# A change to a kernel

A Trainium2 kernel in raw Bass. Each change is traced through the code before it is run; then its result is given, and at the end why.

## The inputs

From the reference program:

~~~python
kernel_name = 'mk_macaron_d1_jaxref_r4_b155b3'
~~~

The reference program's inputs, by name, type and shape:

~~~text
L0_attn_x: float32 [4, 2048, 256]
L0_attn_Wq: float32 [256, 256]
L0_attn_Wk: float32 [256, 256]
L0_attn_Wv: float32 [256, 256]
L0_attn_Wr: float32 [256, 64]
L0_attn_Wo: float32 [256, 256]
L0_ffn_gate_w: float32 [8, 256]
L0_ffn_w1: float32 [8, 256, 256]
L0_ffn_w2: float32 [8, 256, 256]
~~~

## The kernel

This version passes the check below. Parts that the changes do not touch are left out, as marked.

~~~python
import concourse.bass as bass
from concourse import mybir
from contextlib import ExitStack
import numpy as np
F32 = mybir.dt.float32
BF16 = mybir.dt.bfloat16
I32 = mybir.dt.int32
ALU = mybir.AluOpType
ACT = mybir.ActivationFunctionType
AX = mybir.AxisListType
P = 128
D = 256
DK = D // P
# ... lines 14 to 34 left out
def build_ffn(nc, name, src, dst, residual, gate_w, w1, w2, table):
    N = src.shape[0]
    T = N // P
    NE, F, _ = w1.shape
    FK = F // P
    CAP = -(-N // NE)
    J = CAP // P
    SLOT_LO = 32
    SLOT_HI = CAP // SLOT_LO
    ROW = table.shape[1]
    GT = 4
    G = T // GT
    XB = 6
    SB = 3
# ... lines 49 to 54 left out
    NOT_CHOSEN = -8.0
# ... lines 56 to 58 left out
    with ExitStack() as ctx:
        def sb(n, shape, dt=F32):
            return ctx.enter_context(nc.sbuf_tensor(f"{name}_{n}", shape, dt))
        def sem(n):
            return ctx.enter_context(nc.semaphore(f"{name}_{n}"))
        pair = [ctx.enter_context(nc.psum_tensor(f"{name}_pair{i}", [P, 2, 512], F32)) for i in range(2)]
# ... lines 65 to 69 left out
        before = sb("before", [P, P], BF16)
# ... lines 71 to 75 left out
        part = sb("part", [P, 1])
# ... lines 77 to 86 left out
        shift = [sb(f"shift{q}", [P, GT]) for q in range(SB)]
        logitG = sb("logitG", [P, GT * P])
        prob = sb("prob", [P, NE, T])
# ... lines 90 to 112 left out
        def pairs(tile, at, n):
# ... lines 114 to 122 left out
        rows = [words(xn, q * J * ROW, J * ROW, J) for q in range(2)]
# ... lines 124 to 190 left out
        with nc.Block() as block:
            @block.sync
            def _(sp):
# ... lines 194 to 218 left out
                if residual:
                    sp.dma_start(dst, src).then_inc(residual_copied, 16)
# ... lines 221 to 235 left out
            def _(pool):
# ... lines 237 to 241 left out
                pool.tensor_copy(part[:, :], part_i[:, :]).then_inc(consts_ready, 1)
# ... lines 243 to 292 left out
            def _(act):
# ... lines 294 to 299 left out
                def normalise(g):
                    act.wait_ge(rstd_ready, g + 1)
                    for t in range(1, GT):
                        last = act.activation(xnG[g][:, t, :], xin[g % XB][:, t, :], ACT.Identity,
                                              bias=shift[g % SB][:, t:t + 1], scale=rstd[g % SB][:, t:t + 1])
                    last.then_inc(xn_act, 1)
                def turn(g):
# ... lines 307 to 309 left out
                    act.activation(xnT[g % 2], pair[g % 2][:, :, :], ACT.Copy).then_inc(xnT_ready, 1)
# ... lines 311 to 322 left out
                act.activation(prob[:, :, :], work[:, :, :], ACT.Exp).then_inc(exped, 1)
# ... lines 324 to 328 left out
                def expert(e):
                    q = e % 2
                    ring = [pair[(3 * e + s) % 2] for s in range(3)]
# ... lines 332 to 354 left out
            def _(dve):
# ... lines 356 to 388 left out
                dve.tensor_tensor(work[:, :, :].rearrange("p e (g t) -> p e g t", t=GT),
                                  logit.rearrange("p t g e -> p e g t"),
                                  row_g.unsqueeze(1).to_broadcast([P, NE, G, GT]), ALU.subtract).then_inc(shifted, 1)
# ... lines 392 to 395 left out
                def compare(o):
# ... lines 397 to 400 left out
                    if o < NE - 1:
                        last = dve.tensor_tensor(ahead[:, o, o + 1:, :], over_e(prob[:, o, :], NE - 1 - o),
                                                 prob[:, o + 1:, :], ALU.is_ge)
                    last.then_inc(ahead_ready, 1)
                def weigh(o):
# ... lines 406 to 409 left out
                    dve.tensor_tensor(part_sum[o % TH][:, :, :], ahead[:, o, :, :], over_e(prob[:, o, :]),
# ... lines 411 to 419 left out
                ch(dve.scalar_tensor_tensor(out=flat(order[:, :, :]), in0=bank[2][:, :], scalar=-1.0, in1=flat(prob[:, :, :]),
                                            op0=ALU.add, op1=ALU.add))
                dve.tensor_tensor(order[:, :, :], order[:, :, :], work[:, :, :], ALU.min).then_inc(order_ready, 1)
                dve.scalar_tensor_tensor(out=score[:, :, :].rearrange("p t e -> p e t"), in0=by_e(bank[3][:, :]),
                                         scalar=THRESHOLD, in1=prob[:, :, :], op0=ALU.is_lt,
# ... lines 425 to 428 left out
                for n in range(SEARCH):
                    step = -NOT_CHOSEN / 2 / 2 ** n
# ... lines 431 to 434 left out
                    ch(dve.tensor_scalar(got[:, :], bank[0][:, 0:1], float(CAP - N // 2), step, ALU.is_ge, ALU.mult))
                    ch.add(dve.scalar_tensor_tensor(out=cand[:, :], in0=got[:, :], scalar=step / 2, in1=low[:, :],
# ... lines 437 to 470 left out
                def picks(e):
# ... lines 472 to 474 left out
                    def of(a):
                        return a.rearrange("p (t i) -> p t i", i=2).unsqueeze(2).to_broadcast(shape)
                    digit = digits[:, :, :].unsqueeze(1).to_broadcast(shape)
# ... lines 478 to 480 left out
                def finish_picks(e):
                    q = e % 2
                    dve.tensor_scalar(pick_p[q], pick_p[q], part[:, 0:1], None, ALU.mult).then_inc(picks_ready, 1)
                def expert(e):
                    q = e % 2
                    dve.wait_ge(gathered[q], (e // 2 + 1) * 16 * J)
                    dve.tensor_scalar(slot_score[q][:, :], rows[q][:, :, D + e], 0.5, None, ALU.mult
# ... lines 488 to 509 left out
            def _(pe):
# ... lines 511 to 516 left out
                def turn(g):
# ... lines 518 to 521 left out
                    for t in range(GT):
                        for k in range(DK):
                            last = pe.transpose(pair[g % 2][:, k, t * P:(t + 1) * P], xnG[g][:, t, k * P:(k + 1) * P],
# ... lines 525 to 570 left out
                def expert(e):
                    q = e % 2
                    ring = [pair[(3 * e + s) % 2] for s in range(3)]
# ... lines 574 to 578 left out
                    for k in range(DK):
                        for f in range(FK):
                            pe.transpose(ring[0][:, 0, (k * FK + f) * P:(k * FK + f + 1) * P],
                                         w1_in[q][:, f, k * P:(k + 1) * P], ident[:, :])
                    for f in range(FK):
                        for k in range(DK):
                            last = pe.transpose(ring[0][:, 1, (f * DK + k) * P:(f * DK + k + 1) * P],
# ... lines 586 to 588 left out
                    for s in range(2):
                        free(1 + s)
                        for t in range(J // 2):
                            for k in range(DK):
                                last = pe.transpose(ring[1 + s][:, k, t * P:(t + 1) * P],
                                                    rows[q][:, s * (J // 2) + t, k * P:(k + 1) * P], ident[:, :])
# ... lines 595 to 620 left out
def build_attention(nc, x, Wq, Wk, Wv, Wr, Wo, q_parts, k_parts, B):
    N = x.shape[0]
    S = N // B
    TB = S // P
    T = N // P
    H, K = 16, Wr.shape[1] // 16
    HD = D // H
    NF = HD // 2
    HK = H * K
    VW = HD + 1
    EPS = 1e-8
    HALF_SCALE = HD ** -0.25
# ... lines 633 to 636 left out
    KQ = 6 * HD
    KS = KQ + 2
    Q_ROWS = [(0, 3, 0), (3, 2, 0), (5, 1, 0)]
    K_ROWS = [(0, 3, 0), (3, 2, 1), (5, 1, 2)]
    CH = 4
    HALF = P // 2
    NC = TB // CH
    HEADS = B * H
    G = 2
    GP = G * P
    PB = TB // G
    TP = T // G
    PHASES = [(0, 1), (2, 3)]
    LEAD = 5
    SHORT, LONG = 24, 40
    N_SHORT = 4
    TAIL = TP - 4
    NK = G * HK
    NH = G * H
    NEG = -1e30
    ROUND = 1.5 * 2.0 ** 23
    PI = float(np.pi)
    TWO_PI_HI = 6.28125
    TWO_PI_LO = 2.0 * PI - TWO_PI_HI
# ... lines 661 to 691 stand in the diff
    def width(u):
# ... lines 693 to 699 stand in the diff
        turns.append((at, SHORT if m < N_SHORT else LONG))
        at += turns[-1][1]
    posts, free = {}, 0
    for post in range(TAIL):
        done = max(u for u in end_of if block_of[u] < blocks_until(post))
        m = max(free, min(n for n, (start, size) in enumerate(turns) if start > done))
        posts[m], free = post, m + 1
    assert len(posts) == TAIL and max(posts) < len(turns)
    def new_of(m):
        return LEAD + m if LEAD + m < TP else None
    def fin_of(m):
        return LEAD + m - 1 if LEAD + m - 1 < TP else None
    with ExitStack() as ctx:
        def sb(n, shape, dt=F32):
            return ctx.enter_context(nc.sbuf_tensor(f"at_{n}", shape, dt))
        def sem(n):
            return ctx.enter_context(nc.semaphore(f"at_{n}"))
        ring = [ctx.enter_context(nc.psum_tensor(f"at_ring{i}", [P, 1024], F32)) for i in range(2)]
        mix = [ctx.enter_context(nc.psum_tensor(f"at_mix{i}", [P, 512], F32)) for i in range(2)]
        side = ctx.enter_context(nc.psum_tensor("at_side", [P, 1024], F32))
# ... lines 720 to 723 left out
        before = sb("before", [P, P])
# ... lines 725 to 735 left out
        eps_t = sb("eps_t", [P, 1])
# ... lines 737 to 739 left out
        prob = sb("prob", [P, T, HK])
# ... lines 741 to 762 left out
        prods = sb("prods", [P, 4, NF * NK])
        sums = sb("sums", [P, 4, NF * NH])
# ... lines 765 to 769 left out
        rot_a, rot_b, qkr, squares = (prods[:, n, :] for n in range(4))
        w_in = prods[:, 0, :].rearrange("p (k n) -> p k n", k=DK)
        qT = [sb(f"qT{q}", [KS, S], BF16) for q in range(2)]
        kT = [sb(f"kT{q}", [KS, S], BF16) for q in range(2)]
        val = [sb(f"val{q}", [P, TB, K, VW]) for q in range(2)]
        NE_BUF = 5
        BURST = 26
        ew = [sb(f"ew{n}", [P, 1024]) for n in range(NE_BUF)]
        mixed = sb("mixed", [P, CH, K, VW])
        summed = sb("summed", [P, CH, VW])
        recip = sb("recip", [P, CH])
        top = sb("top", [P, NP])
        ntop = sb("ntop", [P, NT])
        shift = sb("shift", [NT, 2, P], BF16)
        xres0 = sb("xres", [P, G, D])
        yout0 = sb("yout", [P, G, D])
        xres = [xres0[:, :, :], prods[:, 0, 0:G * D].rearrange("p (g d) -> p g d", g=G)]
        yout = [yout0[:, :, :], prods[:, 1, 0:G * D].rearrange("p (g d) -> p g d", g=G)]
        names = ("consts_ready pool_step dve_step act_step w_loaded w_scaled x_loaded var_ready rs_ready xn_ready xnT_ps "
# ... lines 789 to 791 left out
                 "s_ps exp_ready av_done u_taken val_ready o_ready max_ps max_taken "
                 "top_ready topT_ps shift_ready shift_loaded max_step "
# ... lines 794 to 797 left out
        qk_loaded = [sem(f"qk_loaded{q}") for q in range(2)]
        x_v = x.rearrange("(t g p) d -> t p g d", g=G, p=P)
        q_pair = q_parts.rearrange("(b h) (f e) a s -> b (h f) e a s", b=B, e=2)
        k_pair = k_parts.rearrange("(b h) (f e) a s -> b (h f) e a s", b=B, e=2)
        def of_head(a, i, turn=0):
            v = a.rearrange("p (b t) (h d) -> p b t h d", b=B, h=H)
            return v[:, (i // H + turn) % B, :, i % H, :]
        def values_of(i):
            return of_head(vo[:, :, :], i, 1)
        def outputs_of(i):
            return of_head(vo[:, :, :], i)
        def values_of_pair(t):
            return of_pair(vo[:, :, :], (t + PB) % TP)
# ... lines 811 to 814 left out
        PRIME_S, PRIME_U, PRIME_M, PRIME_E = 2, 2, 2, NE_BUF
        def schedule(lead, first_visit, unit, last_projections):
            for t in range(LEAD):
                lead(t, t - 1 if t else None)
            first_visit()
            for m, (start, size) in enumerate(turns):
                for at in range(min(size, U - start)):
# ... lines 822 to 828 stand in the diff
            return held["flag"]
        with nc.Block() as block:
            @block.sync
            def _(sp):
                sp.sem_inc(s["shift_loaded"], 32)
                for w, to in ((Wq, w_in[:, :, 0:D]), (Wk, w_in[:, :, D:2 * D]), (Wv, w_all[:, :, 2 * D:3 * D]),
                              (Wr, w_all[:, :, 3 * D:]), (Wo, wo[:, :, :])):
# ... lines 836 to 861 stand in the diff
                    if new is not None and new + 1 < TP:
                        sp.wait_ge(s["xn_ready"], new + 1)
                        sp.dma_start(xin[:, :, :], x_v[new + 1]).then_inc(s["x_loaded"], 16)
                def store_parts(fin):
                    if fin is not None:
                        sp.wait_ge(s["lo_ready"], fin + 1)
                        at = (fin % PB) * GP
                        for n, dst in enumerate((q_pair, k_pair)):
                            for e in range(2):
                                sp.dma_start(dst[fin // PB, :, e, :, at:at + GP], parts[:, 2 * e + n, :, :]).then_inc(s["part_stored"], 16)
                def lead(new, fin):
# ... lines 873 to 888 stand in the diff
                        load_residual(post, 0)
                    if at == (18 if short else 24):
                        store_parts(fin)
                    if at == 16 and post is not None:
                        store_output(post, 0)
                def load_residual(post, q):
                    if post > TAIL:
                        sp.wait_ge(s["post_summed"], post - 1)
                    elif post > 0:
                        sp.wait_ge(s["post_summed"], post)
# ... lines 899 to 913 left out
            def _(pool):
# ... lines 915 to 928 left out
                    ch(pool.memset(cos1[:, f, :], float(np.cos(freq[f]) - 1.0)))
                    ch(pool.memset(sin1[:, f, :], float(np.sin(freq[f]))))
                ch(pool.memset(half_pi[:, :], PI / 2))
                for q in range(2):
# ... lines 933 to 952 stand in the diff
                        pool.wait_ge(s["acc_ready"], t)
                    pp = of_pair(prob[:, :, :], t)
                    if t % PB == 0:
                        pool.tensor_tensor(acc[:, :], pp[:, 0, :], pp[:, 1, :], ALU.add).then_inc(s["acc_ready"], 1)
                        return
# ... lines 958 to 970 stand in the diff
            @block.scalar
            def _(act):
                act.wait_ge(s["w_loaded"], 16 * 5)
                act.wait_ge(s["consts_ready"], 1)
# ... lines 975 to 987 left out
                def weights(u):
                    w = width(u)
                    act.wait_ge(s["s_ps"], u + 1)
                    act.wait_ge(s["av_done"], u + 1)
                    act.activation(ew[u % NE_BUF][:, 0:w], ring[u % 2][:, 0:w], ACT.Exp).then_inc(s["exp_ready"], 1)
# ... lines 993 to 1054 left out
                def lead(new, fin):
                    (copy_turned, copy_v_logits, copy_outputs, softmax_exp, square, high_part, middle_part, low_part, trig,
                     copy_qk, next_rsqrt) = steps(new, fin)
                    for step in (copy_turned, copy_v_logits, copy_qk, softmax_exp, square, high_part, middle_part, low_part,
                                 next_rsqrt, trig):
                        step()
                SHORT_AT = (3, 6, None, 8, 9, 12, 15, 18, 16, 23, 20)
                LONG_AT = (4, 6, 10, 8, 16, 18, 20, 23, BURST + 2, BURST + 4, BURST + 3)
                def unit(u, at, short, new, fin, post):
                    where = SHORT_AT if short else LONG_AT
                    if at in where:
                        steps(new, fin, post)[where.index(at)]()
# ... lines 1067 to 1075 left out
            def _(dve):
# ... lines 1077 to 1091 left out
                def normalise(t):
                    dve.wait_ge(s["rs_ready"], t + 1)
                    dve.wait_ge(s["var_ready"], t + 1)
                    ch(dve.tensor_tensor(rs1[:, :], rs0[:, :], rs0[:, :], ALU.mult))
                    ch(dve.tensor_tensor(rs1[:, :], rs1[:, :], var[:, :], ALU.mult))
                    ch(dve.tensor_scalar(rs1[:, :], rs1[:, :], -0.5, 1.5, ALU.mult, ALU.add))
                    ch(dve.tensor_tensor(rs1[:, :], rs1[:, :], rs0[:, :], ALU.mult))
                    if t > 0:
                        dve.wait_ge(s["xnT_ps"], t)
                    for g in range(G):
                        last = dve.tensor_scalar(xn[:, g, :], xin[:, g, :], mv[:, g, 0:1], rs1[:, g:g + 1], ALU.subtract, ALU.mult)
                    last.then_inc(s["xn_ready"], 1)
                def shift_logits(t):
                    dve.wait_ge(s["vr_copied"], t * 2 + 1)
                    lv = logit[:, :].rearrange("p (n k) -> p n k", k=K)
                    ch(dve.tensor_reduce(small[:, :], lv, AX.X, ALU.max))
                    dve.tensor_tensor(lv, lv, small[:, :].unsqueeze(2).to_broadcast([P, NH, K]), ALU.subtract).then_inc(s["lg_shifted"], 1)
                def node_softmax(t):
                    dve.wait_ge(s["p_exped"], t + 1)
                    ev = lexp[:, :].rearrange("p (n k) -> p n k", k=K)
                    ch(dve.tensor_reduce(small[:, :], ev, AX.X, ALU.add))
                    ch(dve.reciprocal(small[:, :], small[:, :]))
                    dve.tensor_tensor(of_pair(prob[:, :, :], t).rearrange("p g (h k) -> p (g h) k", k=K), ev,
                                      small[:, :].unsqueeze(2).to_broadcast([P, NH, K]), ALU.mult).then_inc(s["p_ready"], 1)
                def probabilities(t):
                    return of_pair(prob[:, :, :], t).rearrange("p g n -> p (g n)")
                def positions(t):
# ... lines 1119 to 1126 left out
                    def turns(out, a, b):
                        n = b - a
                        return dve.tensor_tensor(out.rearrange("p (f n) -> p f n", f=n), freq_t[:, a:b, :].to_broadcast([P, n, NK]),
                                                 base_t[:, :].unsqueeze(1).to_broadcast([P, n, NK]), ALU.mult)
                    ch.add(turns(theta[:, 0:NR * NK], 0, NR))
                    ch(turns(angle[:, NR * NK:], NR, NF))
# ... lines 1133 to 1142 left out
                def node_products(t):
                    dve.wait_ge(s["trig_ready"], t + 1)
                    if t > 0:
                        dve.wait_ge(s["qkT_ps"], t)
                    for n, w in ((0, probabilities(t)), (2, g_t[:, :])):
# ... lines 1148 to 1157 stand in the diff
                    def each(a):
                        return a[:, :, :].unsqueeze(1).to_broadcast([P, 2, NF, NH])
                    later = by_f(sums[:, 2:4, :].rearrange("p c n -> p (c n)"))
                    ch.add(dve.tensor_tensor(by_f(cs_a), later, each(cos1), ALU.mult))
                    ch(dve.tensor_tensor(by_f(cs_b), later, each(sin1), ALU.mult))
                    ch(dve.tensor_tensor(cs_a, cs_a, sums[:, 0:2, :].rearrange("p c n -> p (c n)"), ALU.add))
# ... lines 1164 to 1170 left out
                def rotate(t):
# ... lines 1172 to 1174 left out
                    for out, w in ((rot_a, cosw), (rot_b, sinw)):
                        ch.add(dve.tensor_tensor(fours(out), fours(qk[t % 2][:, :, :].rearrange("p g c -> p (g c)")),
                                                 w.rearrange("p (g w) -> p g w", g=G).unsqueeze(2).to_broadcast([P, G, 4, P]), ALU.mult))
# ... lines 1178 to 1182 left out
                def largest_squares(t):
                    dve.wait_ge(s["squared"], t + 1)
                    ch(dve.tensor_reduce(sq_head[:, :], squares.rearrange("p (n f) -> p n f", f=NF), AX.X, ALU.add))
                    ch(dve.tensor_reduce(sq_tile[:, :], sq_head[:, :], AX.X, ALU.max))
                    dve.tensor_tensor(sq_max[:, :], sq_max[:, :], sq_tile[:, :], ALU.max).then_inc(s["sq_max_ready"], 1)
                def bound(t):
                    dve.wait_ge(s["sq_ps"], t + 1)
# ... lines 1190 to 1197 stand in the diff
                                      pp.unsqueeze(3).to_broadcast([P, CH, K, VW]), ALU.mult).then_inc(s["u_taken"], 1)
                    dve.wait_ge(s["u_taken"], n + 1 + PRIME_U)
                    ch(dve.tensor_reduce(summed[:, :, :], mixed[:, :, :, :].rearrange("p t k w -> p t w k"), AX.X, ALU.add))
                    ch(dve.reciprocal(recip[:, :], summed[:, :, HD]))
# ... lines 1202 to 1212 stand in the diff
                    else:
                        two = top[:, 0:n].rearrange("p (t n) -> p t n", n=2)
                        dve.tensor_tensor(ntop[:, 0:nt], two[:, :, 0], two[:, :, 1], ALU.max).then_inc(s["max_step"], 1)
                    dve.wait_ge(s["max_step"], v * 2 + 1)
                    dve.tensor_scalar(ntop[:, 0:nt], ntop[:, 0:nt], -1.0, None, ALU.mult).then_inc(s["top_ready"], 1)
                    dve.wait_ge(s["topT_ps"], v + 1)
                    dve.wait_ge(s["shift_loaded"], v * 32 + 32)
                    dve.tensor_copy(shift[0:nt, 0, :], ring[0][0:nt, 0:P]).then_inc(s["max_step"], 1)
                    dve.wait_ge(s["max_step"], v * 2 + 2)
                    dve.tensor_tensor(shift[0:nt, 1, :], ring[0][0:nt, 0:P], shift[0:nt, 0, :], ALU.subtract).then_inc(s["shift_ready"], 1)
# ... lines 1223 to 1229 left out
                def find_maxima(v):
                    with dve.If(scores_bounded(dve, v, held) < 1):
                        maxima(v)
                    with dve.Else():
                        dve.sem_inc(s["max_ps"], len(pieces[v]))
                        dve.sem_inc(s["topT_ps"], 1)
                        dve.sem_inc(s["max_taken"], len(pieces[v]))
# ... lines 1237 to 1240 left out
                normalise(0)
                def lead(new, fin):
# ... lines 1243 to 1247 left out
                    positions(new)
                    statistics(new + 1)
                    angles(new)
                    normalise(new + 1)
                    if fin is not None:
# ... lines 1253 to 1261 stand in the diff
                    if u - 2 in end_of:
                        mix_nodes(u - 2)
                    where = SHORT_AT if short else LONG_AT
                    step = where.index(at) if at in where else None
# ... lines 1266 to 1293 stand in the diff
                def last_visit():
                    for u in (U - 2, U - 1):
                        if u in end_of:
                            mix_nodes(u)
                    last_projections()
                schedule(lead, lambda: find_maxima(0), unit, last_visit)
            @block.tensor
            def _(pe):
                held = {}
                pe.sem_inc(s["av_done"], PRIME_E)
# ... lines 1304 to 1329 stand in the diff
                        pe.wait_ge(s["u_taken"], block_of[u] + 1)
                    for n in range(2):
                        first, at = place(u, n)
                        for t in range(first, CH):
                            col = at + (t - first) * P
# ... lines 1335 to 1364 stand in the diff
                def steps(new, fin, post=None, early=False):
                    def turn_inputs():
                        if new is not None:
                            pe.wait_ge(s["xn_ready"], new + 1)
                            if new > 0:
# ... lines 1370 to 1372 left out
                            for g in range(G):
                                for k in range(DK):
                                    lastm = pe.transpose(side[:, (g * DK + k) * P:(g * DK + k + 1) * P], xn[:, g, k * P:(k + 1) * P],
                                                         ident[:, :])
                            lastm.then_inc(s["xnT_ps"], 1)
                    def project(first, n):
                        for g in range(G):
                            for k in range(DK):
                                for h in range(0, P, HALF):
                                    lastm = pe.matmul(side[h:h + HALF, g * 512:g * 512 + n], turned[0][:, g * DK + k, h:h + HALF],
                                                      w_all[:, k, first:first + n], start=(k == 0), stop=(k == DK - 1))
                        return lastm
# ... lines 1385 to 1388 left out
                    def turn_outputs():
                        if post is not None:
# ... lines 1391 to 1399 left out
                            for g in range(G):
                                for k in range(DK):
                                    lastm = pe.transpose(side[:, 512 + (g * DK + k) * P:512 + (g * DK + k + 1) * P],
                                                         vo[:, post * G + g, k * P:(k + 1) * P], ident[:, :])
                            lastm.then_inc(s["oT_ps"], 1)
# ... lines 1405 to 1408 left out
                    def sums_before():
                        if new is not None:
# ... lines 1411 to 1415 left out
                            pp = of_pair(prob[:, :, :], new)
                            first = new % PB == 0
                            pe.matmul(side[:, 0:NK], before[:, :], pp.rearrange("p g n -> p (g n)"), start=True, stop=False,
                                      skip_group_check=True)
                            if not first:
# ... lines 1421 to 1424 left out
                            pe.matmul(side[:, HK:2 * HK], ones[:, :], pp[:, 0, :], start=False, stop=True,
                                      skip_group_check=True).then_inc(s["pos_ps"], 1)
                    def turn_rotated():
                        if fin is not None:
# ... lines 1429 to 1435 left out
                            for n in range(4):
                                for g in range(G):
                                    for h in range(0, P, HALF):
                                        at = (g * 4 + n) * P + h
                                        lastm = pe.matmul(side[h:h + HALF, n * GP + g * P:n * GP + (g + 1) * P],
                                                          qkr[:, at:at + HALF], ident[:, :],
                                                          start=(n % 2 == 0 and g == 0), stop=False, skip_group_check=True)
                            lastm.then_inc(s["qkT_ps"], 1)
                    def take_off(a):
                        for b in range(2):
                            for h in range(0, P, HALF):
                                lastm = pe.matmul(side[h:h + HALF, b * 512:(b + 1) * 512], minus_b[:, h:h + HALF],
                                                  parts[:, 2 * b:2 * b + 2, a, :], start=False, stop=True, skip_group_check=True)
                        return lastm
# ... lines 1450 to 1471 left out
                def lead(new, fin):
                    (turn_inputs, project_values, turn_outputs, output, sums_before, turn_rotated, take_high_off,
                     take_middle_off, turn_squares, project_qk) = steps(new, fin, early=True)
                    for step in (turn_inputs, project_values, project_qk, sums_before, turn_rotated, take_high_off,
                                 take_middle_off, turn_squares):
                        step()
                SHORT_AT = (1, 4, None, None, 9, 10, 13, 16, 19, 21)
                LONG_AT = (1, 3, 7, 9, 13, 15, 17, 20, 24, BURST)
# ... lines 1480 to 1484 left out
                def unit(u, at, short, new, fin, post):
                    if u + 2 < U:
                        if u + 2 in first_unit:
                            begin_visit(first_unit.index(u + 2))
                        scores(u + 2)
                    weigh_until(u - 1)
                    where = SHORT_AT if short else LONG_AT
                    if at in where:
                        steps(new, fin, post)[where.index(at)]()
                    if not short and (at == 0 or at >= BURST):
                        weigh_until(u)
                def project_output(q, at):
                    for g in range(G):
                        for k in range(DK):
                            for h in range(0, P, HALF):
                                lastm = pe.matmul(side[h:h + HALF, at * 512 + g * D:at * 512 + (g + 1) * D], turned[q][:, g * DK + k, h:h + HALF],
                                                  wo[:, k, :], start=(k == 0), stop=(k == DK - 1), skip_group_check=True)
                    return lastm
# ... lines 1503 to 1506 left out
                def last_projections():
                    weigh_until(U - 1)
                    def turn_output(post):
# ... lines 1510 to 1512 left out
                        for g in range(G):
                            for k in range(DK):
                                lastm = pe.transpose(side[:, q * 512 + (g * DK + k) * P:q * 512 + (g * DK + k + 1) * P],
                                                     vo[:, post * G + g, k * P:(k + 1) * P], ident[:, :])
                        lastm.then_inc(s["oT_ps"], 1)
# ... lines 1518 to 1524 left out
def macaron_block(nc, x, Wq, Wk, Wv, Wr, Wo, gate_w, w1, w2, out):
    B, S, _ = x.shape
# ... lines 1527 to 1529 left out
    heads, width = 16, Wq.shape[1] // 16
    table = nc.dram_tensor("table", [N, D + w1.shape[0]], F32).ap()
    q_parts = nc.dram_tensor("q_parts", [B * heads, width, 3, S], BF16).ap()
    k_parts = nc.dram_tensor("k_parts", [B * heads, width, 3, S], BF16).ap()
    build_ffn(nc, "ffn1", x, out, True, gate_w, w1, w2, table)
    build_attention(nc, out, Wq, Wk, Wv, Wr, Wo, q_parts, k_parts, B)
# ... lines 1536 to 1538 left out
def kernel(**inputs):
# ... lines 1540 to 1545 left out
    for name in _INS:
        a = _np.ascontiguousarray(inputs[name])
        arrays[f"in_{name}_dram"] = a
        args.append(nc.dram_tensor(f"in_{name}_dram", a.shape, _mybir.dt.from_np(a.dtype), kind="ExternalInput").ap())
    for i, (shape, dtype) in enumerate(_OUTS):
        dt = _mybir.dt.from_np(_np.dtype(dtype))
        args.append(nc.dram_tensor(f"out_{i}_dram", shape, dt, kind="ExternalOutput").ap())
    macaron_block(nc, *args)
    r = _run(nc, [arrays], core_ids=[0])
    got = tuple(r.results[0][f"out_{i}_dram"] for i in range(len(_OUTS)))
    return got[0]
~~~

## The check

Each version is built for the chip and then run in the instruction-level simulator with its race detector on. The run must end, and the outputs must be finite and agree with the reference within bounds. A version can fail by a data race, a semaphore race, a deadlock, NaN or inf, wrong values, a read of memory that it has not written, or a refusal by the build. The simulator fills memory that was never written with NaN and refuses most reads of bytes that still belong to an earlier tile.

## Change 1, to the kernel above

~~~diff
--- before.py
+++ after.py
@@ -661,31 +661,39 @@
     freq = [float(f) for f in np.float32(1.0) / np.float32(ROPE_BASE) ** (np.arange(0, HD, 2, dtype=np.float32) / HD)]
     NR = sum(1 for f in freq if f * MAX_POS > 3.0)
     assert (TB, H, K, NC, HEADS, NF, NR) == (16, 16, 4, 4, T, 8, 6) and PHASES[-1][-1] == NC - 1
-    visits = [(b * H + h, phase) for b in range(B) for phase in PHASES for h in range(H)]
+    visits = []
+    for b in range(B):
+        for phase in PHASES:
+            n = NC // (phase[-1] + 1)
+            visits += [(tuple(range(b * H + h, b * H + h + n)), phase) for h in range(0, H, n)]
     V = len(visits)
-    units, first_unit, end_of, pieces = [], [], {}, []
-    for v, (i, phase) in enumerate(visits):
-        first_unit.append(len(units))
+    stints = [(v, e, i) for v, (heads, phase) in enumerate(visits) for e, i in enumerate(heads)]
+    units, first_unit, stint_unit, end_of, pieces = [], [], [], {}, []
+    for n, (v, e, i) in enumerate(stints):
+        phase = visits[v][1]
+        if e == 0:
+            first_unit.append(len(units))
+            pieces.append([(h, t, a, min(1024, (t + 1) * P - a)) for h in range(len(visits[v][0])) for c in phase
+                           for t in range(CH * c, CH * c + CH) for a in range(0, (t + 1) * P, 1024)])
+        stint_unit.append(len(units))
         for c in phase:
-            units += [(v, c, 2 * p, 0) for p in range(2 * c)] + [(v, c, CH * c, 0), (v, c, CH * c + 2, 2)]
+            units += [(n, c, 2 * p, 0) for p in range(2 * c)] + [(n, c, CH * c, 0), (n, c, CH * c + 2, 2)]
             end_of[len(units) - 1] = len(end_of)
-        tiles = [CH * c + t for c in phase for t in range(CH)]
-        pieces.append([(t, a, min(1024, (t + 1) * P - a)) for t in tiles for a in range(0, (t + 1) * P, 1024)])
     U = len(units)
     first_unit.append(U)
-    block_of = [sum(1 for e in end_of if e < u) for u in (range(U))]
+    block_of = [sum(1 for e in end_of if e < u) for u in range(U)]
     piece_base = [sum(len(p) for p in pieces[:v]) for v in range(V + 1)]
     def pairs_for(v):
-        i, phase = visits[v]
-        return i // H * PB + (phase[-1] + 1) * CH // G
-    def tiles_of(v):
-        phase = visits[v][1]
-        return phase[0] * CH, CH * len(phase)
+        heads, phase = visits[v]
+        return heads[0] // H * PB + (phase[-1] + 1) * CH // G
+    def shape_of(v):
+        heads, phase = visits[v]
+        return len(heads), CH * phase[0], CH * len(phase), CH * (phase[-1] + 1)
     def blocks_until(pair):
         b, c = pair // PB, pair % PB * G // CH
-        return 1 + max(block_of[u] for u in end_of if visits[units[u][0]][0] // H == b and units[u][1] == c)
+        return 1 + max(block_of[u] for u in end_of if stints[units[u][0]][2] // H == b and units[u][1] == c)
     def place(u, n):
-        v, c, j, t0 = units[u]
+        n0, c, j, t0 = units[u]
         if j < CH * c:
             return 0, n * 512
         return (n, n * 512) if t0 == 0 else (2 + n, n * 256)
@@ -693,7 +701,7 @@
         t, at = place(u, 1)
         return at + (CH - t) * P
     NP = max(len(p) for p in pieces)
-    NT = max(tiles_of(v)[1] for v in range(V))
+    NT = max(shape_of(v)[0] * shape_of(v)[2] for v in range(V))
     turns, at = [], 0
     while at < U:
         m = len(turns)
@@ -822,7 +830,7 @@
                     unit(start + at, at, size == SHORT, new_of(m), fin_of(m), posts.get(m))
             last_projections()
         def scores_bounded(eng, v, held):
-            if v % H == 0:
+            if v == 0 or visits[v][1] != visits[v - 1][1]:
                 pairs = pairs_for(v)
                 eng.wait_ge(s["bounded_ready"], pairs)
                 held["flag"] = eng.value_load(bounded[0:1, pairs - 1:pairs], min_val=0, max_val=1)
@@ -836,26 +844,28 @@
                     sp.dma_start(to, w.rearrange("(k p) n -> p k n", p=P)).then_inc(s["w_loaded"], 16)
                 sp.dma_start(xin[:, :, :], x_v[0]).then_inc(s["x_loaded"], 16)
                 held = {}
-                def load_head(v):
-                    q, (i, phase) = v % 2, visits[v]
+                def load_heads(v):
+                    q, heads = v % 2, visits[v][0]
+                    n, t0, nq, nk = shape_of(v)
                     if v >= 2:
-                        sp.wait_ge(s["av_done"], first_unit[v - 1] + PRIME_E)
+                        sp.wait_ge(s["s_ps"], first_unit[v - 1])
                     sp.wait_ge(s["part_stored"], pairs_for(v) * 64)
-                    q0, k1 = phase[0] * 512, (phase[-1] + 1) * 512
-                    for (dst, src, rows) in ((qT, q_parts, Q_ROWS), (kT, k_parts, K_ROWS)):
-                        for at, n, first in rows:
-                            if src is q_parts:
-                                part, s0 = src[i, :, first:first + n, q0:k1].rearrange("d a s -> a d s"), q0
-                            else:
-                                part, s0 = src[i, :, first, 0:k1].unsqueeze(0).to_broadcast([n, HD, k1]), 0
-                            sp.dma_start(dst[q][at * HD:(at + n) * HD, s0:k1], part).then_inc(qk_loaded[q], 16)
+                    for e, i in enumerate(heads):
+                        for at, m, first in Q_ROWS:
+                            sp.dma_start(qT[q][at * HD:(at + m) * HD, e * nq * P:(e + 1) * nq * P],
+                                         q_parts[i, :, first:first + m, t0 * P:(t0 + nq) * P].rearrange("d a s -> a d s")
+                                         ).then_inc(qk_loaded[q], 16)
+                        for at, m, first in K_ROWS:
+                            sp.dma_start(kT[q][at * HD:(at + m) * HD, e * nk * P:(e + 1) * nk * P],
+                                         k_parts[i, :, first, 0:nk * P].unsqueeze(0).to_broadcast([m, HD, nk * P])
+                                         ).then_inc(qk_loaded[q], 16)
                 def load_shift(v):
                     q = v % 2
-                    t0, n = tiles_of(v)
+                    nt = shape_of(v)[0] * shape_of(v)[2]
                     with sp.If(scores_bounded(sp, v, held) < 1):
                         sp.wait_ge(s["shift_ready"], v + 1)
                         for r in range(2):
-                            sp.dma_start(qT[q][KQ + r:KQ + r + 1, t0 * P:(t0 + n) * P], shift[0:n, r, :]).then_inc(s["shift_loaded"], 16)
+                            sp.dma_start(qT[q][KQ + r:KQ + r + 1, 0:nt * P], shift[0:nt, r, :]).then_inc(s["shift_loaded"], 16)
                     with sp.Else():
                         sp.sem_inc(s["shift_loaded"], 32)
                 def load_x(new):
@@ -873,16 +883,16 @@
                     load_x(new)
                     store_parts(fin)
                 def first_visit():
-                    load_head(0)
+                    load_heads(0)
                     load_shift(0)
-                    load_head(1)
+                    load_heads(1)
                 def unit(u, at, short, new, fin, post):
                     if u + 2 in first_unit and u + 2 < U:
                         load_shift(first_unit.index(u + 2))
-                    if u - 1 in first_unit:
-                        v = first_unit.index(u - 1) + 1
+                    if u + 1 in first_unit:
+                        v = first_unit.index(u + 1) + 1
                         if 1 < v < V:
-                            load_head(v)
+                            load_heads(v)
                     if at == 0:
                         load_x(new)
                     if at == 2 and post is not None:
@@ -933,20 +943,25 @@
                     ch(pool.memset(qT[q][KQ:KS, :], 0.0))
                     ch(pool.memset(kT[q][KQ:KS, :], 1.0))
                 pool.memset(eps_t[:, :], EPS).then_inc(s["consts_ready"], 1)
-                def weigh_values(v):
-                    q, i, pairs = v % 2, visits[v][0], pairs_for(v)
-                    n = sum(tiles_of(v))
+                def weigh_values(n):
+                    v, e, i = stints[n]
+                    q, pairs, nk = v % 2, pairs_for(v), shape_of(v)[3]
+                    tiles = slice(e * nk, e * nk + nk)
                     if v >= 2:
                         pool.wait_ge(s["av_done"], first_unit[v - 1] + PRIME_E)
                     pool.wait_ge(s["p_ready"], pairs)
                     pool.wait_ge(s["vr_copied"], pairs * 2)
-                    vv, pp = values_of(i)[:, 0:n, :], of_head(prob[:, :, :], i)[:, 0:n, :]
-                    pool.tensor_tensor(val[q][:, 0:n, :, HD], pp, eps_t[:, :].unsqueeze(2).to_broadcast([P, n, K]),
+                    vv, pp = values_of(i)[:, 0:nk, :], of_head(prob[:, :, :], i)[:, 0:nk, :]
+                    pool.tensor_tensor(val[q][:, tiles, :, HD], pp, eps_t[:, :].unsqueeze(2).to_broadcast([P, nk, K]),
                                        ALU.add).then_inc(s["val_ready"], 1)
-                    pool.wait_ge(s["val_ready"], v * 2 + 1)
-                    pool.tensor_tensor(val[q][:, 0:n, :, 0:HD], vv.unsqueeze(2).to_broadcast([P, n, K, HD]),
-                                       val[q][:, 0:n, :, HD].unsqueeze(3).to_broadcast([P, n, K, HD]),
+                    pool.wait_ge(s["val_ready"], n * 2 + 1)
+                    pool.tensor_tensor(val[q][:, tiles, :, 0:HD], vv.unsqueeze(2).to_broadcast([P, nk, K, HD]),
+                                       val[q][:, tiles, :, HD].unsqueeze(3).to_broadcast([P, nk, K, HD]),
                                        ALU.mult).then_inc(s["val_ready"], 1)
+                def weigh_visit(v):
+                    for n, (w, e, i) in enumerate(stints):
+                        if w == v:
+                            weigh_values(n)
                 def add_up(t):
                     pool.wait_ge(s["pos_ps"], t + 1)
                     if t > 0:
@@ -958,13 +973,13 @@
                     ch(pool.tensor_tensor(acc[:, :], acc[:, :], pp[:, 0, :], ALU.add))
                     pool.tensor_tensor(acc[:, :], acc[:, :], pp[:, 1, :], ALU.add).then_inc(s["acc_ready"], 1)
                 def first_visit():
-                    weigh_values(0)
-                    weigh_values(1)
+                    weigh_visit(0)
+                    weigh_visit(1)
                 def unit(u, at, short, new, fin, post):
                     if u - 2 in first_unit:
                         v = first_unit.index(u - 2) + 1
                         if 1 < v < V:
-                            weigh_values(v)
+                            weigh_visit(v)
                     if at == (10 if short else 14) and new is not None:
                         add_up(new)
                 schedule(lambda new, fin: add_up(new), first_visit, unit, lambda: None)
@@ -1148,10 +1163,10 @@
                         ch.add(dve.tensor_tensor(prods[:, n:n + 2, :].rearrange("p c (f n) -> p (c f) n", n=NK),
                                                  cs[:, :, :].rearrange("p c (f n) -> p (c f) n", n=NK),
                                                  w.unsqueeze(1).to_broadcast([P, 2 * NF, NK]), ALU.mult))
-                def node_sums():
+                def node_sums(n):
                     ch.wait()
-                    ch(dve.tensor_reduce(sums[:, :, :].rearrange("p c n -> p (c n)"),
-                                         prods[:, :, :].rearrange("p c (n k) -> p (c n) k", k=K), AX.X, ALU.add))
+                    ch(dve.tensor_reduce(sums[:, n:n + 2, :].rearrange("p c n -> p (c n)"),
+                                         prods[:, n:n + 2, :].rearrange("p c (n k) -> p (c n) k", k=K), AX.X, ALU.add))
                 def turn_weights():
                     def by_f(a):
                         return a.rearrange("p (c f n) -> p c f n", c=2, f=NF)
@@ -1190,8 +1205,7 @@
                     ch(dve.tensor_reduce(sq_top[:, :], side[0:1, 0:P], AX.X, ALU.max))
                     dve.tensor_scalar(bounded[:, t:t + 1], sq_top[:, :], LIMIT / 2, None, ALU.is_le).then_inc(s["bounded_ready"], 1)
                 def mix_nodes(u):
-                    v, c = units[u][:2]
-                    i, n = visits[v][0], end_of[u]
+                    i, c, n = stints[units[u][0]][2], units[u][1], end_of[u]
                     dve.wait_ge(s["av_done"], u + 1 + PRIME_E)
                     pp = of_head(prob[:, :, :], i)[:, c * CH:(c + 1) * CH, :]
                     dve.tensor_tensor(mixed[:, :, :, :], mix[n % 2][:, 0:CH * K * VW].rearrange("p (t k w) -> p t k w", t=CH, k=K),
@@ -1202,11 +1216,11 @@
                     dve.tensor_tensor(outputs_of(i)[:, c * CH:(c + 1) * CH, :], summed[:, :, 0:HD],
                                       recip[:, :].unsqueeze(2).to_broadcast([P, CH, HD]), ALU.mult).then_inc(s["o_ready"], 1)
                 def maxima(v):
-                    for n, (t, a, w) in enumerate(pieces[v]):
+                    for n, (h, t, a, w) in enumerate(pieces[v]):
                         dve.wait_ge(s["max_ps"], piece_base[v] + n + 1)
                         src = ring[n % 2][:, 0:w]
                         dve.tensor_reduce(top[:, n:n + 1], src, AX.X, ALU.max).then_inc(s["max_taken"], 1)
-                    n, nt = len(pieces[v]), tiles_of(v)[1]
+                    n, nt = len(pieces[v]), shape_of(v)[0] * shape_of(v)[2]
                     dve.wait_ge(s["max_taken"], piece_base[v + 1] + PRIME_M)
                     if n == nt:
                         dve.tensor_copy(ntop[:, 0:nt], top[:, 0:nt]).then_inc(s["max_step"], 1)
@@ -1253,9 +1267,10 @@
                         largest_squares(fin)
                         bound(fin)
                     node_products(new)
-                    node_sums()
-                SHORT_AT = (1, 6, 8, None, 10, 12, 13, 14, 20, 21)
-                LONG_AT = (2, 5, 8, 10, 14, 17, 20, 22, 25, 31)
+                    node_sums(0)
+                    node_sums(2)
+                SHORT_AT = (0, 1, 6, 8, None, 10, 12, 13, 14, 18, 19, 20, 21, 23)
+                LONG_AT = (1, 2, 5, 8, 10, 14, 17, 20, 22, 30, 32, 25, 34, 33)
                 def unit(u, at, short, new, fin, post):
                     if u + 2 in first_unit and u + 2 < U:
                         find_maxima(first_unit.index(u + 2))
@@ -1266,28 +1281,32 @@
                     more = new is not None and new + 1 < TP
                     if step == 0 and fin is not None:
                         turn_weights()
+                    if step == 1 and fin is not None:
                         rotate(fin)
-                    if step == 1 and new is not None:
+                    if step == 2 and new is not None:
                         shift_logits(new)
-                    if step == 2 and new is not None:
+                    if step == 3 and new is not None:
                         node_softmax(new)
-                    if step == 3 and post is not None:
+                    if step == 4 and post is not None:
                         add_residual(post, 0, 1)
-                    if step == 4 and new is not None:
+                    if step == 5 and new is not None:
                         positions(new)
-                    if step == 5 and new is not None:
+                    if step == 6 and new is not None:
                         angles(new)
-                    if step == 6 and fin is not None:
+                    if step == 7 and fin is not None:
                         largest_squares(fin)
-                    if step == 7 and more:
+                    if step == 8 and more:
                         statistics(new + 1)
-                    if step == 8 and fin is not None:
-                        bound(fin)
                     if step == 9 and new is not None:
                         node_products(new)
-                        if more:
-                            normalise(new + 1)
-                        node_sums()
+                    if step == 10 and new is not None:
+                        node_sums(0)
+                    if step == 11 and fin is not None:
+                        bound(fin)
+                    if step == 12 and new is not None:
+                        node_sums(2)
+                    if step == 13 and more:
+                        normalise(new + 1)
                 def last_projections():
                     for post in range(TAIL, TP):
                         add_residual(post, post % 2, post % 2)
@@ -1304,26 +1323,29 @@
                 pe.wait_ge(s["consts_ready"], 1)
                 pe.wait_ge(s["w_scaled"], 1)
                 def scores(u):
-                    v, c, j, t0 = units[u]
-                    q = v % 2
+                    stint, c, j, t0 = units[u]
+                    v, e, i = stints[stint]
+                    q, nq, nk = v % 2, shape_of(v)[2], shape_of(v)[3]
+                    qc, kc = e * nq * P + (c - visits[v][1][0]) * 512, (e * nk + j) * P
                     pe.wait_ge(s["exp_ready"], u + 1)
                     for n in range(2):
                         t, at = place(u, n)
                         w = (CH - t) * P
                         late = j + n == CH * c + t
                         for h in range(0, P, HALF):
-                            lastm = pe.matmul(ring[u % 2][h:h + HALF, at:at + w], kT[q][:, (j + n) * P + h:(j + n) * P + h + HALF],
-                                              qT[q][:, c * 512 + t * P:(c + 1) * 512], start=True, stop=not late)
+                            lastm = pe.matmul(ring[u % 2][h:h + HALF, at:at + w], kT[q][:, kc + n * P + h:kc + n * P + h + HALF],
+                                              qT[q][:, qc + t * P:qc + 512], start=True, stop=not late)
                         if late:
                             for h in range(0, P, HALF):
                                 lastm = pe.matmul(ring[u % 2][h:h + HALF, at:at + P], ident_b[:, h:h + HALF], late_kq[:, :],
                                                   start=False, stop=True)
                     lastm.then_inc(s["s_ps"], 1)
                 def weighted(u):
-                    v, c, j, t0 = units[u]
-                    q = v % 2
-                    if u in first_unit:
-                        pe.wait_ge(s["val_ready"], v * 2 + 2)
+                    stint, c, j, t0 = units[u]
+                    v, e, i = stints[stint]
+                    q, tile = v % 2, e * shape_of(v)[3] + j
+                    if u in stint_unit:
+                        pe.wait_ge(s["val_ready"], stint * 2 + 2)
                     pe.wait_ge(s["exp_ready"], u + 1 + PRIME_S)
                     begin = u == 0 or u - 1 in end_of
                     if begin:
@@ -1335,30 +1357,33 @@
                             for h in range(0, P, HALF):
                                 lastm = pe.matmul(mix[block_of[u] % 2][h:h + HALF, t * K * VW:(t + 1) * K * VW],
                                                   ew[u % NE_BUF][:, col + h:col + h + HALF],
-                                                  val[q][:, j + n, :, :].rearrange("p k w -> p (k w)"),
+                                                  val[q][:, tile + n, :, :].rearrange("p k w -> p (k w)"),
                                                   start=(begin and n == 0 and t == first),
                                                   stop=(u in end_of and n == 1), skip_group_check=True)
                     lastm.then_inc(s["av_done"], 1)
                 def score_rows(v):
                     q = v % 2
+                    heads, t0, nq, nk = shape_of(v)
                     pe.wait_ge(s["exp_ready"], first_unit[v] + PRIME_S)
-                    for n, (t, a, w) in enumerate(pieces[v]):
+                    for n, (h, t, a, w) in enumerate(pieces[v]):
+                        at = (h * nq + t - t0) * P
+                        k0 = h * nk * P + a
                         pe.wait_ge(s["max_taken"], piece_base[v] + n + 1)
                         for b in range(0, w, 512):
                             wb = min(512, w - b)
                             end = a + b + wb == (t + 1) * P
-                            lastm = pe.matmul(ring[n % 2][:, b:b + wb], qT[q][0:KQ, t * P:(t + 1) * P],
-                                              kT[q][0:KQ, a + b:a + b + wb], start=True, stop=not end)
+                            lastm = pe.matmul(ring[n % 2][:, b:b + wb], qT[q][0:KQ, at:at + P],
+                                              kT[q][0:KQ, k0 + b:k0 + b + wb], start=True, stop=not end)
                             if end:
                                 lastm = pe.matmul(ring[n % 2][:, b + wb - P:b + wb], ident_b[:, :], late_qk[:, :],
                                                   start=False, stop=True)
                         lastm.then_inc(s["max_ps"], 1)
                     pe.wait_ge(s["top_ready"], v + 1)
-                    nt = tiles_of(v)[1]
+                    nt = heads * nq
                     pe.transpose(ring[0][0:nt, 0:P], ntop[:, 0:nt], ident[:, :]).then_inc(s["topT_ps"], 1)
                 def begin_visit(v):
                     need_none = scores_bounded(pe, v, held)
-                    pe.wait_ge(qk_loaded[v % 2], (v // 2) * 96 + 96)
+                    pe.wait_ge(qk_loaded[v % 2], 96 * sum(len(visits[w][0]) for w in range(v % 2, v + 1, 2)))
                     with pe.If(need_none < 1):
                         score_rows(v)
                         pe.wait_ge(s["shift_loaded"], v * 32 + 64)
~~~

### Trace

1. Hunks in order.
- Visits: `visits` now holds tuples of heads, and `stints`, `stint_unit` and `shape_of` are new. `pieces` gains a head index, and `NT` is recomputed (shapes of `ntop`, `shift`).
- `scores_bounded`: reloads the flag when the phase changes.
- Sync: `load_heads` loads several heads into `qT[q]`, `kT[q]`. Its reuse wait moves from `av_done` to `s_ps`, and its place moves from `u - 1 in first_unit` to `u + 1 in first_unit`. `load_shift` writes columns from 0.
- Pool: `weigh_values` per stint, `weigh_visit` per visit; `val[q]`, `val_ready`.
- Vector: `node_sums(n)` is split, `mix_nodes` and `maxima` are reindexed, and the step tables grow to 14 entries.
- Tensor: `scores`, `weighted` and `score_rows` get new columns, and the `qk_loaded` count is a sum.

2. Shapes. The assert gives TB=16, H=16, K=4, NC=4, so PB=8. Phase (0,1) has n = 4//2 = 2 heads a visit, and phase (2,3) has n = 1. Batch 0 has visits 0..7 with two heads and visits 8..23 with one. `shape_of` gives (2, 0, 8, 8) and (1, 8, 8, 16). A head in phase (0,1) has 2 + 4 = 6 units, so a visit has 12; in phase (2,3) it has 6 + 8 = 14. Hence `first_unit` = 0, 12, ..., 84 for v = 0..7, then 96, 110, and so on.

3. Do the operands fit? For phase (0,1), the e=1 columns of `qT` and `kT` end at 2*8*128 = 2048 = S. For phase (2,3), `qT` uses 0:1024 and `kT` uses 0:2048. `val` tiles reach 8+8 = 16 = TB. `scores` with c=1, e=1 has qc = 1024 + 512 = 1536, ending at 2048. With c=3 in phase (2,3), qc = 512, ending at 1024. All are in bounds.

4. Maxima. Phase (0,1) has 2 heads times 8 tiles, each at most 1024 wide: 16 pieces with nt = 16, so the `n == nt` copy runs. Phase (2,3) has 8 tiles of two pieces: 16 pieces with nt = 8, so the pairwise max runs. NP is 16 and NT is 16. `transpose(ring[0][0:nt, 0:P], ntop[:, 0:nt], ...)` writes 16 partitions, and the shift DMA moves 16 rows of 128 into 2048 columns. The counts agree.

5. Is the new reuse wait strong enough? `sp.wait_ge(s["s_ps"], first_unit[v - 1])` asks for the scores of units 0..first_unit[v-1]-1, which are all of visit v-2 and older. `qT` and `kT` are read only by `scores` and `score_rows` in the printed code. `score_rows(v-2)` is earlier on the tensor queue, and the Trainium skill's TensorE page says matmuls complete in program order. Reuse is ordered. The `qk_loaded` sum for v=2 is 96*(2+2) = 384, against 4 heads times 6 DMAs times 16 = 384. It matches.

6. Can the sync engine meet its other wait at the new place? The line is `sp.wait_ge(s["part_stored"], pairs_for(v) * 64)`. The producer is `store_parts` on the same engine: 4 DMAs of 16, so 64 per pair. Program order on this engine therefore matters: every needed store must be issued before the wait.

7. First trips: v=0..7 have pairs_for = 0 + 2*4//2 = 4, a wait for 256. The leads run `lead(t, t - 1)` for t = 0..4 and store fin 0..3, which is 4*64 = 256. These pass.

8. Middle trip, the phase change: pairs_for(8) = 0 + 4*4//2 = 8, a wait for 512, so fin 7 must be stored. `fin_of(m)` = LEAD + m - 1 = 4 + m, so fin 7 belongs to m = 3. N_SHORT = 4 and SHORT = 24, so turns start at 0, 24, 48, 72. `if at == (18 if short else 24): store_parts(fin)` puts the stores of fin 4, 5, 6, 7 at units 18, 42, 66, 90.

9. Where is `load_heads(8)`? `if u + 1 in first_unit: v = first_unit.index(u + 1) + 1` gives v = 8 when u + 1 = first_unit[7] = 84, so u = 83. That is at = 11 of turn 3. At that point 4 + 3 = 7 pairs have been stored, and `part_stored` can reach at most 448. The wait asks for 512.

10. Does something else supply the missing 64? The printed lines increment `part_stored` only in `store_parts`. The only sync priming printed is `sp.sem_inc(s["shift_loaded"], 32)`. The sync lines of turn 3 that could run before unit 83 are at 0, 2 and 16, none a store of parts. The passing version checks the count: its visits had 6 units, so head visit 16 was loaded at u - 1 = first_unit[15] = 90, unit 91, just after the store at unit 90. That arrangement needed the very order that is now reversed, so the constants are read correctly.

11. Does the hang spread? The sync engine stands at unit 83 and never issues `store_parts(7)` at unit 90, the only source of the missing increments. The tensor engine reaches `begin_visit(8)` in unit 94 and waits for `qk_loaded[0]` = 96*(2+2+2+2+1) = 864, of which only 768 arrive. It stops for good. No data-dependent branch avoids this, since the `part_stored` wait stands outside every If.

12. Remaining places. Pool calls `weigh_visit(8)` at unit 86 and waits for `p_ready` 8; `node_softmax(7)` is in turn 2, so that clears. `val_ready` is n*2+1 and stint*2+2, in stint order on both sides. `av_done` for v still covers visit v-2. On the vector engine, `node_sums(0)` and `node_sums(2)` each begin with `ch.wait()` after `node_products`, and next turn's `rotate` overwrites `prods` only after both. `bound` keeps its slots 20 and 25. `normalise` moves to 23 and 33, still before the next turn's `load_x` and `turn_inputs`. `scores_bounded` reloads at v=8 and v=24, where phases alternate. Nothing there fails earlier on the printed lines.

13. Weighing: the self-wait on the sync queue at unit 83 is certain on every schedule: 512 wanted, 448 possible, the rest behind the wait itself. No race or bad address was found ahead of it. The forecast is a deadlock in the first batch at the change from phase (0,1) to (2,3).

Verdict before the run: it deadlocks (chance of passing: 3 in 100).

### Result

The version deadlocked.

~~~text
DeadlockException: Deadlock detected!
simulate(): machine quiescent with 14 timeline(s) still parked — deadlock:
  Core 0: SP waits for an instruction of its own.
  The program has branches, so an instruction said to be still to come may never run.
  Core 0: SP is stuck at I-3532 (DMACopy, kernel.py:855): at_part_stored (Sem179) is 448 and must be >= 512. SP I-3539 (DMACopy, kernel.py:881) would add 16, but comes 6 instructions after this wait, on the same engine; 99 more instructions would add to it.
  Core 0: PL is stuck at I-5679 (EventSemapho
~~~

## Trying a fix

Steps 8 to 11 found it: SP's wait at kernel.py:855, `at_part_stored` 448 against 512, is `load_heads(8)` at unit 83; line 881 is `store_parts(7)` at unit 90. The repair must place the load after unit 90 and before `begin_visit(8)` at 94.

~~~diff
--- before.py
+++ after.py
@@ -890,6 +890,6 @@
                     if u + 2 in first_unit and u + 2 < U:
                         load_shift(first_unit.index(u + 2))
-                    if u + 1 in first_unit:
-                        v = first_unit.index(u + 1) + 1
+                    if u - 7 in first_unit:
+                        v = first_unit.index(u - 7) + 1
                         if 1 < v < V:
                             load_heads(v)
~~~

Visit 8 now loads at unit 91, with all 512 increments issued at unit 90 or before. Visits 24 and 32 load at 313 and 411, after their last stores at 240 and 400. Each load still precedes `begin_visit` by three or five units, and its `s_ps` wait is unchanged. The remaining risk is a race the deadlock hid, perhaps in the split `node_sums` or the moved `normalise`, whose neighbours are partly left out. Chance of passing: 83 in 100.

The patched version passed the check.

The pass confirms that the order on the sync queue was the fault; the patched version was not run on a chip. The patch cures it, but the try's "must place the load after unit 90" is too strict: unit 90 itself, behind `store_parts`, would do too. Every visit from 2 on now loads eight units later than in the change, six later than in the first kernel's rule, which gives up the early start.

## Why change 1 failed

An instruction behind an unmet wait on one queue cannot satisfy that wait; the rule comes from the message and the code's order. Before the change, `if u - 1 in first_unit` kept the load one unit behind the store it needs. That rule alone would not cure the change: with visits of 12 units it loads visit 8 at unit 85, still ahead of the store at unit 90, so the longer visits reverse the order even without the earlier place. A chip would hang too (not run): the printed lines give no other source for the missing increments.

The trace in hindsight. The forecast was right, and steps 6 to 9 decided it. One detail of step 10 is false: place 16 of turn 3 is unit 72 + 16 = 88, after unit 83, so its lines cannot run before the wait, while `load_shift(7)` at unit 82, which step 10 does not list, can. Neither stores parts, so the count and the forecast stand. Step 10's claim of no other source also rests partly on left-out sync lines; the message supports it by naming the same engine's later DMA as the next that would add. Step 12 leaves out the reloads of `scores_bounded` at v=32, 48, 56, 72 and 80, where the phase changes too. On step 5, the patched version passes with the `s_ps` wait unchanged, but with the loads placed later, so the run does not test that wait at the change's early place.

To carry over. When a load changes place on a queue that also issues the stores it waits for, whether by its own rule or because the visits that place it grew, compute at the first visit of each phase how many stores precede the wait in program order, and compare that with the threshold.
